# A small GpSimd memset placed ahead of each indirect row gather of the message loop, with its own one-column SBUF scratch tensor

A Trainium2 kernel in raw Bass, reviewed for correctness before it was run.

## The reference

~~~python
import numpy as np
import jax
import jax.numpy as jnp
def _softmax(x, axis=-1):
    return jax.nn.softmax(x, axis=axis)
def _gelu(x):
    return jax.nn.gelu(x, approximate=True)
def _silu(x):
    return jax.nn.silu(x)
def _sigmoid(x):
    return jax.nn.sigmoid(x)
def _layernorm(x, axis=-1, eps=1e-05):
    m = jnp.mean(x, axis=axis, keepdims=True)
    v = jnp.var(x, axis=axis, keepdims=True)
    return (x - m) / jnp.sqrt(v + eps)
def _scatter_add(tgt, idx, src, axis=0):
    return tgt.at[idx].add(src)
def _segment_sum(src, seg, n):
    return jax.ops.segment_sum(src, seg, n)
kernel_name = 'mk_gnn_preln_d1_gnn_r8_d8cb73'
def setup_inputs(seed: int=0):
    np.random.seed(seed)
    _w = jnp.asarray
    def _rec_inputs():
        import jax
        import jax.numpy as jnp
        _gk = jax.random.key(seed)
        x = -0.0001006 + 1 * jax.random.normal(jax.random.fold_in(_gk, 1), (12500, 48), jnp.float32)
        src = jax.random.randint(jax.random.fold_in(_gk, 2), (400000,), 0, 12500, jnp.int32)
        dst = jnp.minimum((12500 * jax.random.uniform(jax.random.fold_in(_gk, 3), (400000,)) ** 2.0).astype(jnp.int32), 99999)
        _o = jnp.argsort(dst, stable=True)
        src = src[_o]
        dst = dst[_o]
        edge_attr_32 = 0.000189758 + 1.00013 * jax.random.normal(jax.random.fold_in(_gk, 11), (400000, 32), jnp.float32)
        return (x, src, dst, edge_attr_32)
    x, src, dst, edge_attr_32 = _rec_inputs()
    def _L0_gnn_setup():
        import jax, jax.numpy as jnp
        import numpy as np
        N_NODES = 12500
        key = jax.random.key(seed)
        k1, k2, k3, k4, k5, k6 = jax.random.split(key, 6)
        node_dim, edge_dim, hidden = (48, 32, 128)
        E = 200000
        x = jax.random.normal(k1, (N_NODES, node_dim), dtype=jnp.float32)
        edge_index = jax.random.randint(k2, (2, E), 0, N_NODES, dtype=jnp.int64)
        edge_attr = jax.random.normal(k3, (E, edge_dim), dtype=jnp.float32)
        in_dim = 2 * node_dim + edge_dim
        s1 = 1.0 / np.sqrt(in_dim)
        s2 = 1.0 / np.sqrt(hidden)
        W1 = jax.random.uniform(k4, (in_dim, hidden), minval=-s1, maxval=s1, dtype=jnp.float32)
        b1 = jax.random.uniform(k5, (hidden,), minval=-s1, maxval=s1, dtype=jnp.float32)
        W2 = jax.random.uniform(k6, (hidden, node_dim), minval=-s2, maxval=s2, dtype=jnp.float32)
        b2 = jnp.zeros((node_dim,), dtype=jnp.float32)
        return {'x': x, 'edge_index': edge_index, 'edge_attr': edge_attr, 'W1': W1, 'b1': b1, 'W2': W2, 'b2': b2}
    _L0_gnn_all = _L0_gnn_setup()
    _L0_gnn_in = {k: v for k, v in _L0_gnn_all.items() if k in ('W1', 'b1', 'W2', 'b2')}
    del _L0_gnn_all
    return {'x': x, 'src': src, 'dst': dst, 'edge_attr_32': edge_attr_32, 'L0_gnn_W1': _L0_gnn_in['W1'], 'L0_gnn_b1': _L0_gnn_in['b1'], 'L0_gnn_W2': _L0_gnn_in['W2'], 'L0_gnn_b2': _L0_gnn_in['b2']}
def reference(x, src, dst, edge_attr_32, L0_gnn_W1, L0_gnn_b1, L0_gnn_W2, L0_gnn_b2):
    import jax
    import jax.numpy as jnp
    def _L0_gnn_ref(x, edge_index, edge_attr, W1, b1, W2, b2):
        import jax, jax.numpy as jnp
        import numpy as np
        N_NODES = 12500
        src, dst = (edge_index[0], edge_index[1])
        x_i = x[dst]
        x_j = x[src]
        tmp = jnp.concatenate([x_i, x_j, edge_attr], axis=1)
        h = jax.nn.relu(tmp @ W1 + b1)
        msg = h @ W2 + b2
        out = jax.ops.segment_sum(msg, dst, num_segments=N_NODES)
        return out
    edge_index = jnp.stack([src, dst])
    h = jnp.maximum(_layernorm(x, axis=-1), 0.0)
    x = x + _L0_gnn_ref(h, edge_index, edge_attr_32, L0_gnn_W1, L0_gnn_b1, L0_gnn_W2, L0_gnn_b2)
    return x
_drawn_inputs = setup_inputs
def setup_inputs(seed=0):
    import zlib
    import numpy as np
    out = dict(_drawn_inputs(seed))
    spreads = {'L0_gnn_b2': (0.0, 0.1)}
    factors = {}
    for name, (base, spread) in spreads.items():
        noise = np.random.default_rng([zlib.crc32(name.encode()), seed]).standard_normal(out[name].shape)
        drawn = base * np.exp(spread * noise) if base else spread * noise
        out[name] = jnp.asarray(drawn.astype(out[name].dtype))
    for name, factor in factors.items():
        out[name] = (out[name] * factor).astype(out[name].dtype)
    return out
~~~

## The kernel before

This version passed the check below.

Parts that the change does not touch are left out, as marked.

~~~python
from contextlib import ExitStack
import concourse.bass as bass
from concourse import mybir
F32 = mybir.dt.float32
I32 = mybir.dt.int32
F32R = mybir.dt.float32r
ALU = mybir.AluOpType
ACT = mybir.ActivationFunctionType
AX = mybir.AxisListType
ds = bass.ds
P = 128
BANK = 512
TILES = 4
SLOTS = 4
WIN = 48
EPS = 1e-5
PAD_NODE = 64
PERIOD = 8
BLOCKS = 9
RUN_PARTS = (6, 5)
PARTS = sum(RUN_PARTS)
LOW_BITS = 12
SPLIT_BITS = 6
WORD_SHIFT = 12
FIELD_SHIFT = 24
FIELD_MARK = 1 << FIELD_SHIFT + SPLIT_BITS - 1
HT_SLOTS = 4
EARLY = 16
EARLY_A = 32
EARLY_B = 8
EARLY_C = 24
FOLD = 4
LEAD = 4
STEP_TILES = (3, 3)
ROUND = len(STEP_TILES)
IDX_SLOTS = 2 * SLOTS
IDX_AHEAD = 3
ROUND_TILES = sum(STEP_TILES)
LEAD_TILES = LEAD // ROUND * ROUND_TILES
GATHER_TILES = PERIOD // ROUND * ROUND_TILES
CYCLE_TILES = GATHER_TILES + TILES
CYCLES = 108
EXTRA = 12
EXTRA_TILES = EXTRA // ROUND * ROUND_TILES
PAD_TILES = 7
COUNT_PIECES = 2 * PERIOD
ALL_TILES = EARLY * TILES + LEAD_TILES + CYCLES * CYCLE_TILES - TILES + EXTRA_TILES
def gnn(nc, x_rows, x_main, x_last, x_t, src_t, src_p, dst_t, dst_n, edge_t, w1, b1, w2, b2, out_t):
    feat, n_nodes = x_t.shape
    edge_feat, edge_cols = edge_t.shape
    hidden = w1.shape[1]
    n_tiles = edge_cols // P
    e_cols = TILES * P
    cycles = CYCLES
    groups = EARLY + LEAD + cycles * (PERIOD + 1) - 1 + EXTRA
    true_tiles = n_tiles - PAD_TILES
    n_edges = true_tiles * P
    items = cycles - 1
    fetched = LEAD + cycles * PERIOD + EXTRA
    early_tiles = EARLY * TILES
    p_cols = items * e_cols // P
    span = BLOCKS * P
    whole = feat * 2 // 3
    words = feat + whole
    runs = TILES * len(RUN_PARTS)
    full = n_nodes // P
    last = n_nodes - full * P
    node_tiles = full + 1
    padded = node_tiles * P
    chunk_tiles, units = 14, 7
    chunks = node_tiles // chunk_tiles
    e_row = 64
    k_rows = e_row + edge_feat
    h_rows = 2 * feat + 1
    late = 16
    late_groups = late + 2
    front = n_nodes * 95 // 100
    pieces = 5
    front_piece = front // pieces
    gen_cols, gen_k = 500, 5
    rounds = n_nodes // (gen_cols * gen_k)
    assert hidden == P and 0 < last < P and feat == WIN and k_rows <= P
    assert chunks * chunk_tiles == node_tiles and chunk_tiles == 2 * units
    assert n_tiles == ALL_TILES and cycles > EARLY + 5
    assert BLOCKS * PARTS >= node_tiles and RUN_PARTS[0] * words <= BANK and runs == PERIOD
    assert PERIOD == 2 * SLOTS and LEAD == SLOTS and early_tiles == EARLY_A + EARLY_B + EARLY_C
    assert rounds * gen_cols * gen_k == n_nodes and front_piece * pieces == front
    a_table = nc.dram_tensor("a_table", [padded, hidden], F32).ap()
    b_table = nc.dram_tensor("b_table", [padded, hidden], F32).ap()
    dst_row = nc.dram_tensor("dst_row", [P, n_tiles], F32).ap()
    key_row = nc.dram_tensor("key_row", [P, p_cols], F32).ap()
    base_row = nc.dram_tensor("base_row", [1, groups], F32).ap()
    ctx = ExitStack()
    with ctx:
        def sb(name, shape, dt=F32):
            return ctx.enter_context(nc.sbuf_tensor(name, shape, dt))
        def sem(name):
            return ctx.enter_context(nc.semaphore(name))
        nodes = sb("nodes", [P, padded])
        src_sb = sb("src_sb", [P, n_tiles], I32)
        dst_sb = sb("dst_sb", [P, n_tiles], I32)
        dst_rel = sb("dst_rel", [P, n_tiles])
        gath = sb("gath", [P, SLOTS, TILES, hidden])
        lhs = sb("lhs", [k_rows, SLOTS, e_cols])
        rhs = sb("rhs", [k_rows, SLOTS, hidden])
        onehot = sb("onehot", [P, IDX_SLOTS, STEP_TILES[0], WIN])
        deg = sb("deg", [WIN, SLOTS])
        deg_diag = sb("deg_diag", [P, 2, FOLD * WIN])
        sums = sb("sums", [P, FOLD * WIN])
        sums_p = sb("sums_p", [P, WIN])
        idx = sb("idx", [P, IDX_SLOTS, STEP_TILES[0]], I32)
        work = sb("work", [P, node_tiles * feat])
        h_tab = sb("h_tab", [P, BLOCKS * PARTS, words], F32R)
        early_c = sb("early_c", [P, EARLY_C, feat])
        early_stat = sb("early_stat", [P, 5, early_tiles])
        p_hot_sb = sb("p_hot", [P, 2 * chunk_tiles * 2 * feat], F32R)
        early_now = sb("early_now", [P, TILES, feat])
        p_h = sb("p_h", [P, TILES, feat])
        rhs_p = sb("rhs_p", [P, hidden])
        p_b2_deg = sb("p_b2_deg", [P, 2, feat])
        p_deg = sb("p_deg", [P, 1])
        key_sb = sb("key_sb", [P, 3, max(p_cols, chunk_tiles * whole // 2)])
        key_iota = sb("key_iota", [P, BLOCKS])
        part_from = sb("part_from", [P, PARTS + 1])
        sq_sb = sb("sq_sb", [P, 16, feat])
        stat = sb("stat", [P, 5, chunk_tiles])
        ident_r = sb("ident_r", [P, P], F32R)
        h_t = sb("h_t", [h_rows, HT_SLOTS, 2 * P], F32R)
        w_raw = sb("w_raw", [h_rows, 2, hidden])
        w_ab = sb("w_ab", [h_rows, 2, 2, hidden], F32R)
        w2_wide = sb("w2_wide", [hidden, P])
        b2_wide = sb("b2_wide", [P, P])
        ident = sb("ident", [P, P])
        ones_col = sb("ones_col", [P, 1])
        iota_gen = sb("iota_gen", [P, gen_cols])
        iota_part = sb("iota_part", [P, 1])
        base_f = sb("base_f", [1, groups])
        base_i = sb("base_i", [1, groups], I32)
        covered = sb("covered", [P, 1])
        counted = sb("counted", [P, COUNT_PIECES])
        flag = sb("flag", [1, 1], I32)
        late_min = sb("late_min", [1, 2])
        settled = sb("settled", [1, 1], I32)
        gen_idx = sb("gen_idx", [P, 2], I32)
        gen_dst = sb("gen_dst", [P, 2])
        gen_rel = sb("gen_rel", [P, gen_k])
        gen_off = sb("gen_off", [P, gen_k])
        gen_msg = sb("gen_msg", [P, feat])
        w2_sb, b2_bc = w2_wide[:, 0:feat], b2_wide[:, 0:feat]
        out_sb = nodes[0:feat, 0:n_nodes]
        half_stage = chunk_tiles * 2 * hidden
        ab_stage = nodes[:, 0:2 * half_stage].rearrange("p (b j t h) -> p b j t h", b=2, j=chunk_tiles, t=2)
        win_at = 2 * half_stage
        slot_cols = [STEP_TILES[u % ROUND] * P for u in range(SLOTS)]
        slot_at = [win_at + sum(slot_cols[0:u]) for u in range(SLOTS)]
        dst_bc = [nodes[e_row:e_row + WIN, slot_at[u]:slot_at[u] + slot_cols[u]] for u in range(SLOTS)]
        first_at = win_at + sum(slot_cols)
        first_node = nodes[e_row:e_row + WIN, first_at:first_at + groups]
        bc_at = first_at + groups
        base_bc = nodes[:, bc_at:bc_at + groups]
        early_at = bc_at + groups
        early_a = nodes[:, early_at:early_at + EARLY_A * feat].rearrange("p (t f) -> p t f", f=feat)
        gath_cols = gath[:].rearrange("p s t h -> p (s t h)")
        early_b = gath_cols[:, SLOTS * e_cols - EARLY_B * feat:SLOTS * e_cols].rearrange("p (t f) -> p t f", f=feat)
        assert EARLY_B * feat <= e_cols
        pack_low = (key_sb[:, 0:2, :].rearrange("p a c -> p (a c)")[:, 0:chunk_tiles * whole],
                    onehot[:].rearrange("p s t w -> p (s t w)")[:, 0:chunk_tiles * whole])
        spread_i = sq_sb[:].rearrange("p t f -> p (t f)")[:, 0:chunk_tiles * whole].rearrange(
            "p (j w) -> p j w", w=whole).bitcast(I32)
        h_pair = p_hot_sb[:].rearrange("p (b j f) -> p b j f", b=2, j=chunk_tiles)
        early_h = dst_sb[:, 0:early_tiles * feat].bitcast(F32).rearrange("p (t f) -> p t f", f=feat)
        early_parts = ((early_b, 0, EARLY_B), (early_a[:, 0:16, :], EARLY_B, 16), (early_a[:, 16:32, :], EARLY_B + 16, 16),
                       (early_c[:, 0:12, :], EARLY_B + EARLY_A, 12), (early_c[:, 12:24, :], EARLY_B + EARLY_A + 12, 12))
        held = EARLY_B + EARLY_A + 12
        p_dst_bc = nodes[e_row:e_row + WIN, 0:e_cols]
        dst_nat = dst_rel[:]
        gen_oh = h_tab[:].rearrange("p q f -> p (q f)")[:, 0:gen_k * gen_cols].rearrange("p (k c) -> p k c", k=gen_k)
        x_sb = work[:].rearrange("p (j f) -> p j f", f=feat)
        x_sb_i = x_sb.bitcast(I32)
        at = 0
        def part(cols):
            nonlocal at
            at += cols
            assert at <= node_tiles * feat
            return work[:, at - cols:at]
        p_hot = p_hot_sb[:, 0:2 * BLOCKS * P].rearrange("p (b i e) -> p b i e", b=2, i=BLOCKS)
        p_key = part(e_cols)
        assert e_cols <= chunk_tiles * feat
        p_sel = part(2 * PARTS * words).rearrange("p (b w j) -> p b w j", b=2, j=PARTS)
        p_words = part(TILES * words).rearrange("p (t w) -> p t w", t=TILES)
        p_words_i = p_words.bitcast(I32)
        p_low = part(TILES * whole).rearrange("p (t w) -> p t w", t=TILES).bitcast(I32)
        p_bits = part(TILES * whole).rearrange("p (t w) -> p t w", t=TILES).bitcast(I32)
        p_h_i = p_h[:].bitcast(I32)
        p_above = part((PARTS + 1) * TILES).rearrange("p (j t) -> p j t", t=TILES)
        p_mask = part(PARTS * TILES).rearrange("p (j t) -> p j t", t=TILES)
        p_lhs = part(e_cols)
        p_r = part(e_cols).rearrange("p (t h) -> p t h", t=TILES)
        p_onehot = part(TILES * WIN).rearrange("p (t w) -> p t w", t=TILES)
        inside = sq_sb[:].rearrange("p t f -> p (t f)").rearrange("p (b c) -> p b c", b=2)
        gen_z = gath[:, 0, 0, :]
        gen_b = gath[:, 1, 0, :]
        gen_a = gath[:, 2, 0, :]
        gen_zt = gath[:, 3, 0, :]
        ps = ctx.enter_context(nc.psum_tensor("ps", [P, 8, BANK], F32))
        ps_ab = ps[:, 0:4, :].rearrange("p s (j w) -> p s j w", j=2)
        ps_ht = ps[0:2 * feat, 4:6, 0:2 * P]
        ps_z = ps[:, 0:2, :]
        ps_sum = ps[:, 2, 0:FOLD * WIN]
        ps_out = ps[:, 3, 0:FOLD * WIN]
        ps_end = ps[:, 5, 0:FOLD * WIN]
        ps_sum_p = ps[:, 2, FOLD * WIN:(FOLD + 1) * WIN]
        ps_out_p = ps[0:feat, 3, FOLD * WIN:(FOLD + 1) * WIN]
        ps_cov = ps[0:1, 4, 0:1]
        ps_run = ps[:, 4:6, 0:RUN_PARTS[0] * words]
        ps_p = ps[:, 6, :]
        iota_ps = ps[:, 7, 0:WIN]
        key_iota_ps = ps[:, 7, WIN:WIN + BLOCKS]
        stores = ((0, 3), (3, 7))
        store_of = [k for k, (u0, u1) in enumerate(stores) for _ in range(u0, u1)]
        x_first, x_second, x_rest = sem("x_first"), sem("x_second"), sem("x_rest")
        x_tail, xt_in, pads_zero = sem("x_tail"), sem("xt_in"), sem("pads_zero")
        w_in, we_in, w2_in = sem("w_in"), sem("we_in"), sem("w2_in")
        dst_in, dst_nat_in, src_in = sem("dst_in"), sem("dst_nat_in"), sem("src_in")
        dst_float, dst_row_stored = sem("dst_float"), sem("dst_row_stored")
        tail_zero, ident_zero, ident_ready = sem("tail_zero"), sem("ident_zero"), sem("ident_ready")
        ones_ready, iota_ready, iota_copied = sem("ones_ready"), sem("iota_ready"), sem("iota_copied")
        base_step, base_ready, base_stored, base_spread = sem("base_step"), sem("base_ready"), sem("base_stored"), sem("base_spread")
        rel_ready, wide_ready = sem("rel_ready"), sem("wide_ready")
        first_ready, inside_step = sem("first_ready"), sem("inside_step")
        cov_summed, flag_ready = sem("cov_summed"), sem("flag_ready")
        settled_step, settled_ready = sem("settled_step"), sem("settled_ready")
        stat_step, var_ready, std_ready, rstd_ready = sem("stat_step"), sem("var_ready"), sem("std_ready"), sem("rstd_ready")
        h_ready, h_turned, ht_ready = sem("h_ready"), sem("h_turned"), sem("ht_ready")
        prod_ready, ab_ready = sem("prod_ready"), sem("ab_ready")
        b_stored = [[sem(f"b_stored{k}_{b}") for b in range(2)] for k in range(len(stores))]
        a_stored = [[sem(f"a_stored{k}_{b}") for b in range(2)] for k in range(len(stores))]
        idx_ready, hot_ready, hott_ready = sem("idx_ready"), sem("hot_ready"), sem("hott_ready")
        gathered = [sem(f"gathered{u}") for u in range(SLOTS)]
        loaded = [sem(f"loaded{u}") for u in range(SLOTS)]
        dst_loaded = [sem(f"dst_loaded{u}") for u in range(SLOTS)]
        z_lead, z_added, r_ready = sem("z_lead"), sem("z_added"), sem("r_ready")
        summed, sums_copied, b2_ready = sem("summed"), sem("sums_copied"), sem("b2_ready")
        end_folded, out_added = sem("end_folded"), sem("out_added")
        out_stored = sem("out_stored")
        g_idx_in, g_e_in, g_gathered = sem("g_idx_in"), sem("g_e_in"), sem("g_gathered")
        g_z, g_step, g_r, g_turned, g_rt = sem("g_z"), sem("g_step"), sem("g_r"), sem("g_turned"), sem("g_rt")
        g_prod, g_msg, g_hot, g_sum, g_acc = sem("g_prod"), sem("g_msg"), sem("g_hot"), sem("g_sum"), sem("g_acc")
        key_step, key_stored = sem("key_step"), sem("key_stored")
        hi_ready, lo_ready, wide_zero, w_hi_ready, w_lo_ready = sem("hi_ready"), sem("lo_ready"), sem("wide_zero"), sem("w_hi_ready"), sem("w_lo_ready")
        p_key_in, p_loaded, p_dst_in = sem("p_key_in"), sem("p_loaded"), sem("p_dst_in")
        p_hot_ready, p_run_done, p_above_ready, p_mask_ready = sem("p_hot_ready"), sem("p_run_done"), sem("p_above_ready"), sem("p_mask_ready")
        p_picked, p_h_ready, p_lhs_ready = sem("p_picked"), sem("p_h_ready"), sem("p_lhs_ready")
        p_dst_hot, p_dst_hot_t, p_r_ready = sem("p_dst_hot"), sem("p_dst_hot_t"), sem("p_r_ready")
        p_b2_ready, p_copied = sem("p_b2_ready"), sem("p_copied")
        p_out_added = sem("p_out_added")
        early_in, early_step, early_var = sem("early_in"), sem("early_step"), sem("early_var")
        early_rows = [sem(f"early_rows{q}") for q in range(5)]
        early_std, early_rstd, early_ready = sem("early_std"), sem("early_rstd"), sem("early_ready")
        early_kept = sem("early_kept")
        pack_step, packed, words_kept = sem("pack_step"), sem("packed"), sem("words_kept")
        ident_copied = sem("ident_copied")
        unpack_step, p_unpacked = sem("unpack_step"), sem("p_unpacked")
        waited = sem("waited")
        a_rows = a_table.rearrange("(j p) h -> p j h", p=P)
        b_rows = b_table.rearrange("(j p) h -> p j h", p=P)
        dst_flat = dst_row.rearrange("p t -> (p t)").unsqueeze(0)
        key_flat = key_row.rearrange("p t -> (p t)").unsqueeze(0)
        def group_of(k, it):
            if k < LEAD:
# ... lines 271 to 323 left out
        def _(sp):
# ... lines 325 to 377 left out
                if c == 5:
                    sp.dma_start(out_sb[:, win_at:bc_at], x_t[:, win_at:bc_at]).then_inc(xt_in, 16)
                    sp.wait_ge(key_step, 4)
                    sp.dma_start(key_row, key_sb[:, 2, 0:p_cols]).then_inc(key_stored, 16)
                    sp.wait_ge(dst_row_stored, 16)
                    sp.wait_ge(ones_ready, 3)
                    for k in range(SLOTS):
                        load_edges(k, 0, True)
                if c == 6:
                    sp.wait_ge(key_stored, 16)
                    sp.wait_ge(words_kept, 1)
                    load_key(0, 0, True)
            def load_a(k, it):
                g, u = group_of(k, it), k % SLOTS
                base = sp.value_load(base_i[0:1, ds(g, 1)], min_val=0, max_val=n_nodes - WIN)
                sp.dma_start(rhs[0:WIN, u, :], a_table[ds(base, WIN), :]).then_inc(loaded[u], 16)
            def store_front(k):
                part = slice(k * front_piece, (k + 1) * front_piece)
                if k == 0:
                    sp.wait_ge(settled_ready, 1)
                    sp.wait_ge(out_added, fetched - late)
                    sp.wait_ge(p_out_added, place_p(items - 1, 0) + 1)
                front_settled = sp.value_load(settled[0:1, 0:1], min_val=0, max_val=1)
                with sp.If(front_settled > 0):
                    sp.dma_start(out_t[:, part], out_sb[:, part]).then_inc(out_stored, 16)
                with sp.Else():
                    sp.nop()
            def load_tail(g, tile, z_before):
                if z_before is not None:
                    sp.wait_ge(summed, z_before)
                sp.dma_start(p_dst_bc, dst_flat[:, ds(tile * P, e_cols)].partition_broadcast(WIN)).then_inc(p_dst_in, 16)
                sp.dma_start(p_lhs[feat:e_row, :], edge_t[0:edge_feat // 2, ds(tile * P, e_cols)]).then_inc(p_loaded, 16)
                sp.dma_start(p_lhs[e_row + WIN:P, :], edge_t[edge_feat // 2:edge_feat, ds(tile * P, e_cols)]
                             ).then_inc(p_loaded, 16)
                base = sp.value_load(base_i[0:1, ds(g, 1)], min_val=0, max_val=n_nodes - WIN)
                sp.dma_start(rhs_p[e_row:e_row + WIN, :], a_table[ds(base, WIN), :]).then_inc(p_loaded, 16)
            def cycle(c, it, first=False, final=False, more=True):
                for j in range(PERIOD + EXTRA if final else PERIOD):
                    k = LEAD + c * PERIOD + j
                    if k >= SLOTS:
                        load_edges(k, it, False)
                        load_a(k, it)
                    if final and 0 <= j - 2 - EXTRA < pieces:
                        store_front(j - 2 - EXTRA)
                    if j == 0 and 0 < c <= EARLY:
                        load_tail(c - 1 + it, (c - 1 + it) * TILES, step_summed(c - 1, 6, it) if c > 1 else None)
                    if j == 4 and not first:
                        load_tail(p_group(c - 1, it), p_tile(c - 1, it),
                                  step_summed(c, 2, it) if c <= EARLY else step_summed(c - 1, 6, it))
                    if j == PERIOD - 2 and more:
                        load_key(c + 1, it)
            for k in range(len(stores)):
                sp.wait_ge(a_stored[k][0], 16 * ((chunks + 1) // 2))
                sp.wait_ge(a_stored[k][1], 16 * (chunks // 2))
            for k in range(SLOTS):
                load_a(k, 0)
            for b in (1, 0):
                for k in range(len(stores)):
                    sp.wait_ge(b_stored[k][b], 16 * ((chunks + 1 - b) // 2))
                sp.dma_start(out_sb[:, b * half_stage:(b + 1) * half_stage], x_t[:, b * half_stage:(b + 1) * half_stage]
                             ).then_inc(xt_in, 16)
            sp.wait_ge(words_kept, chunks)
            cycle(0, 0, first=True)
            cycle(1, 0)
            with sp.Fori(0, EARLY - 2) as it:
                cycle(2, it)
            cycle(EARLY, 0)
            cycle(EARLY + 1, 0)
            with sp.Fori(0, cycles - 4 - EARLY) as it:
                cycle(EARLY + 2, it)
            cycle(cycles - 2, 0, more=False)
            cycle(cycles - 1, 0, final=True, more=False)
            sp.wait_ge(flag_ready, 1)
            outside = sp.value_load(flag[0:1, 0:1], min_val=0, max_val=n_edges)
            with sp.If(outside > 0):
                sp.wait_ge(out_added, fetched)
                sp.wait_ge(p_out_added, items + EARLY)
                def load_tile(t):
                    sp.dma_start(gen_idx[:, 0:1], src_t[:, ds(t, 1)], allow_slow_non_contiguous=True).then_inc(g_idx_in, 16)
                    sp.dma_start(gen_idx[:, 1:2], dst_t[:, ds(t, 1)], allow_slow_non_contiguous=True).then_inc(g_idx_in, 16)
                    sp.dma_start(lhs[e_row:k_rows, 1, 0:P], edge_t[:, ds(t * P, P)]).then_inc(g_e_in, 16)
                load_tile(0)
                with sp.Fori(1, true_tiles) as t:
                    sp.wait_ge(g_acc, t * rounds)
                    sp.sem_inc(waited)
                    load_tile(t)
                sp.wait_ge(g_acc, true_tiles * rounds)
            with sp.Else():
                sp.wait_ge(out_added, fetched)
                sp.wait_ge(p_out_added, items + EARLY)
            sp.dma_start(out_t[:, front:n_nodes], out_sb[:, front:n_nodes]).then_inc(out_stored, 16)
            front_settled = sp.value_load(settled[0:1, 0:1], min_val=0, max_val=1)
            with sp.If(front_settled < 1):
                for k in range(pieces):
                    part = slice(k * front_piece, (k + 1) * front_piece)
                    sp.dma_start(out_t[:, part], out_sb[:, part]).then_inc(out_stored, 16)
            with sp.Else():
                sp.nop()
            sp.wait_ge(out_stored, 16 * (pieces + 1))
        @block.gpsimd
        def _(pool):
            nc.gpsimd.memset(x_sb[:, full, :], 0.0).then_inc(tail_zero, 1)
            nc.gpsimd.memset(ident[:], 0.0).then_inc(ident_zero, 1)
            pool.wait_ge(ident_zero, 1)
            nc.gpsimd.affine_select(out=ident[:], in_=ident[:], compare_op=ALU.not_equal, fill=1.0, base=0,
                                    pattern=[[-1, P]], channel_multiplier=1).then_inc(ident_ready, 1)
            nc.gpsimd.memset(ones_col[:], 1.0).then_inc(ones_ready, 1)
            nc.gpsimd.iota(iota_gen[:, 0:WIN], [[1, WIN]], base=0, channel_multiplier=0,
                           allow_small_or_imprecise_dtypes=True).then_inc(iota_ready, 1)
            nc.gpsimd.iota(iota_part[:], [[0, 1]], base=0, channel_multiplier=1,
                           allow_small_or_imprecise_dtypes=True).then_inc(iota_ready, 1)
            nc.gpsimd.iota(key_iota[:], [[P, BLOCKS]], base=0, channel_multiplier=1,
                           allow_small_or_imprecise_dtypes=True).then_inc(iota_ready, 1)
            nc.gpsimd.iota(part_from[:], [[span, PARTS + 1]], base=0, channel_multiplier=0,
                           allow_small_or_imprecise_dtypes=True).then_inc(iota_ready, 1)
            pool.wait_ge(early_in, 16)
            for q, (rows, first, count) in enumerate(early_parts):
                for t in range(count):
                    pool.indirect_dma_start(rows[:, t, :], None, x_rows, bass.IndirectOffsetOnAxis(
                        ap=src_sb[:, first + t:first + t + 1], axis=0)).then_inc(early_rows[q], 16)
            for k in range(len(stores)):
                pool.wait_ge(b_stored[k][0], 16 * ((chunks + 1) // 2))
                pool.wait_ge(b_stored[k][1], 16 * (chunks // 2))
            def gather_group(k, it):
                s, u, v = it * PERIOD + k, k % SLOTS, k % IDX_SLOTS
                pool.wait_ge(idx_ready, s + 1)
                if k >= SLOTS:
                    pool.wait_ge(summed, s - SLOTS + 1)
                pool.sem_inc(waited)
                for t in range(step_tiles(k)):
                    pool.indirect_dma_start(
                        gath[:, u, t, :], None, b_table,
                        bass.IndirectOffsetOnAxis(ap=idx[:, v, t:t + 1], axis=0)).then_inc(gathered[u], 16)
            for k in range(LEAD):
                if k == SLOTS - 1:
                    pool.wait_ge(early_ready, 1)
                gather_group(k, 0)
            with pool.Fori(0, cycles) as it:
                for k in range(LEAD, LEAD + PERIOD):
                    gather_group(k, it)
            for k in range(fetched - EXTRA, fetched):
                gather_group(k, 0)
            nc.gpsimd.iota(iota_gen[:, WIN:gen_cols], [[1, gen_cols - WIN]], base=WIN, channel_multiplier=0,
                           allow_small_or_imprecise_dtypes=True).then_inc(iota_ready, 1)
            nc.gpsimd.iota(gen_off[:], [[gen_cols, gen_k]], base=0, channel_multiplier=0,
                           allow_small_or_imprecise_dtypes=True).then_inc(iota_ready, 1)
            pool.wait_ge(flag_ready, 1)
            outside = pool.value_load(flag[0:1, 0:1], min_val=0, max_val=n_edges)
            with pool.If(outside > 0):
                pool.wait_ge(summed, fetched)
                with pool.Fori(0, true_tiles) as t:
                    pool.wait_ge(g_idx_in, 32 * (t + 1))
                    pool.sem_inc(waited)
                    pool.indirect_dma_start(gen_b, None, b_table, bass.IndirectOffsetOnAxis(
                        ap=gen_idx[:, 0:1], axis=0)).then_inc(g_gathered, 16)
                    pool.indirect_dma_start(gen_a, None, a_table, bass.IndirectOffsetOnAxis(
                        ap=gen_idx[:, 1:2], axis=0)).then_inc(g_gathered, 16)
            with pool.Else():
                pool.nop()
        @block.scalar
        def _(act):
            def root(c):
                act.wait_ge(var_ready, c + 1)
                nc.scalar.activation(stat[:, 3, :], stat[:, 2, :], ACT.Sqrt).then_inc(std_ready, 1)
            def keep_hi(c):
                act.wait_ge(h_ready, c + 1)
                if c >= 2:
                    act.wait_ge(h_turned, (c - 1) * units)
                nc.scalar.copy(h_pair[:, c % 2, :, 0:feat], x_sb[:, c * chunk_tiles:(c + 1) * chunk_tiles, :]).then_inc(hi_ready, 1)
            def keep_words(c):
                part = slice(c * chunk_tiles, (c + 1) * chunk_tiles)
                act.wait_ge(packed, c + 1)
                nc.scalar.copy(h_tab[:, part, 0:feat], x_sb[:, part, :])
                nc.scalar.copy(h_tab[:, part, feat:words], pack_low[c % 2].rearrange("p (j w) -> p j w", w=whole)
                               ).then_inc(words_kept, 1)
            def take_ht(n):
                act.wait_ge(h_turned, n + 1)
                if n >= HT_SLOTS:
                    act.wait_ge(prod_ready, n - HT_SLOTS + 1)
                nc.scalar.copy(h_t[0:2 * feat, n % HT_SLOTS, :], ps_ht[:, n % 2, :]).then_inc(ht_ready, 1)
            def take_ab(c, u):
                act.wait_ge(prod_ready, c * units + u + 1)
                if c >= 2:
                    act.wait_ge(b_stored[store_of[u]][c % 2], 16 * (c // 2))
                    act.wait_ge(a_stored[store_of[u]][c % 2], 16 * (c // 2))
                nc.scalar.copy(ab_stage[:, c % 2, 2 * u:2 * u + 2, :, :].rearrange("p j t h -> p j (t h)"),
                               ps_ab[:, (c * units + u) % 4, :, :]).then_inc(ab_ready, 1)
            act.dma_start(src_sb[:, 0:early_tiles], src_t[:, 0:early_tiles]).then_inc(early_in, 16)
            act.wait_ge(ident_ready, 1)
            nc.scalar.copy(ident_r[:], ident[:]).then_inc(ident_copied, 1)
            root(0)
            act.wait_ge(w_in, 80)
            nc.scalar.copy(w_ab[:, 0, :, :], w_raw[:]).then_inc(w_hi_ready, 1)
            keep_hi(0)
            take_ht(0)
            for c in range(chunks):
                for u in range(units):
                    if u == 1 and c + 1 < chunks:
                        root(c + 1)
                    if u == 3 and c + 1 < chunks:
                        keep_hi(c + 1)
                    if c * units + u + 1 < chunks * units:
                        take_ht(c * units + u + 1)
                    take_ab(c, u)
                    if u == units - 2 and c >= 4:
                        keep_words(c - 4)
                    if c == chunks - 1 and u == 0:
                        act.wait_ge(src_in, 32)
                        for s in range(LEAD + IDX_AHEAD):
                            nc.scalar.copy(idx[:, s, 0:step_tiles(s)], src_sb[:, ds(tile_of(s, 0), step_tiles(s))]
                                           ).then_inc(idx_ready, 1)
            act.wait_ge(iota_ready, 4)
            nc.scalar.copy(iota_ps, iota_gen[:, 0:WIN]).then_inc(iota_copied, 1)
            nc.scalar.copy(key_iota_ps, key_iota[:]).then_inc(iota_copied, 1)
            act.wait_ge(w2_in, 32)
            for k in range(len(stores)):
                act.wait_ge(b_stored[k][0], 16 * ((chunks + 1) // 2))
                act.wait_ge(b_stored[k][1], 16 * (chunks // 2))
                act.wait_ge(a_stored[k][0], 16 * ((chunks + 1) // 2))
                act.wait_ge(a_stored[k][1], 16 * (chunks // 2))
            act.wait_ge(rel_ready, kinds)
            act.wait_ge(first_ready, 1)
            def take_idx(k, it):
                s, u, n = it * PERIOD + k, k % IDX_SLOTS, step_tiles(k)
                if k >= IDX_SLOTS:
                    act.wait_ge(summed, s - IDX_SLOTS + 1)
                nc.scalar.copy(idx[:, u, 0:n], src_sb[:, ds(tile_of(k, it), n)]).then_inc(idx_ready, 1)
            def weigh_b2(k, it):
                s, u = it * PERIOD + k, k % SLOTS
                act.wait_ge(hott_ready, s + 1)
                if k >= 2 * FOLD:
                    act.wait_ge(summed, fold_summed(k - 2 * FOLD, it))
                act.sem_inc(waited)
                c0 = k % FOLD * WIN
                nc.scalar.activation(deg_diag[0:WIN, k // FOLD % 2, c0:c0 + WIN], ident[0:WIN, 0:WIN], ACT.Copy,
                                     scale=deg[:, u:u + 1]).then_inc(b2_ready, 1)
            def rectify(k, it):
                s, u = it * PERIOD + k, k % SLOTS
                act.wait_ge(z_added, s + 1)
                z = gath[:, u, 0:step_tiles(k), :]
                nc.scalar.activation(z, z, ACT.Relu).then_inc(r_ready, 1)
            def copy_sums(k, it, n=FOLD):
                act.wait_ge(summed, it * PERIOD + k + 1)
                nc.scalar.copy(sums[:, 0:n * WIN], ps_sum[:, 0:n * WIN]).then_inc(sums_copied, 1)
            def copy_sums_tail(k, it):
                act.wait_ge(summed, it * PERIOD + k + 1)
                nc.scalar.copy(sums_p[:], ps_sum_p).then_inc(p_copied, 1)
            def pick(r, c, it):
                n, t, q = c + it, r // 2, r % 2
                act.wait_ge(p_run_done, n * runs + r + 1)
                act.wait_ge(p_mask_ready, 2 * n + t // 2 + 1)
                if q == 0 and (t >= 2 or c):
                    act.wait_ge(p_h_ready, n * TILES + t - 1)
                act.sem_inc(waited)
                for j in range(RUN_PARTS[q]):
                    at_j = RUN_PARTS[0] * q + j
                    m = nc.scalar.activation(p_sel[:, t % 2, :, at_j], ps_run[:, q, j * words:(j + 1) * words], ACT.Copy,
                                             scale=p_mask[:, at_j, t:t + 1])
                m.then_inc(p_picked, 1)
            def keep_tail_h(place, turned):
                act.wait_ge(p_dst_hot_t, place + 1)
# ... lines 639 to 1338 left out
_INS = ["x_rows", "x_main", "x_last", "x_t", "src_t", "src_p", "dst_t", "dst_n", "edge_t", "w1", "b1", "w2", "b2"]
# ... lines 1340 to 1354 left out
def kernel(x, src, dst, edge_attr_32, L0_gnn_W1, L0_gnn_b1, L0_gnn_W2, L0_gnn_b2):
# ... lines 1356 to 1361 left out
    for name, a in zip(_INS, given):
        arrays[f"in_{name}"] = a
        args.append(nc.dram_tensor(f"in_{name}", a.shape, mybir.dt.from_np(a.dtype), kind="ExternalInput").ap())
    out = nc.dram_tensor("out_t", given[3].shape, F32, kind="ExternalOutput").ap()
# ... lines 1366 to 1369 left out
~~~

## The change

The change puts a short GpSimd instruction between consecutive indirect gathers, so that descriptor generation for `gath` is spaced out on the Pool queue. It allocates a private `[P, 1]` tensor `spacer` and clears it before every `indirect_dma_start` in `gather_group`. No other instruction uses `spacer`, so the semaphore protocol and the arithmetic stay as they were.

~~~diff
--- before.py
+++ after.py
@@ -136,8 +136,9 @@
         iota_part = sb("iota_part", [P, 1])
         base_f = sb("base_f", [1, groups])
         base_i = sb("base_i", [1, groups], I32)
         covered = sb("covered", [P, 1])
+        spacer = sb("spacer", [P, 1])
         counted = sb("counted", [P, COUNT_PIECES])
         flag = sb("flag", [1, 1], I32)
         late_min = sb("late_min", [1, 2])
         settled = sb("settled", [1, 1], I32)
@@ -504,8 +505,9 @@
                 if k >= SLOTS:
                     pool.wait_ge(summed, s - SLOTS + 1)
                 pool.sem_inc(waited)
                 for t in range(step_tiles(k)):
+                    nc.gpsimd.memset(spacer[:], 0.0)
                     pool.indirect_dma_start(
                         gath[:, u, t, :], None, b_table,
                         bass.IndirectOffsetOnAxis(ap=idx[:, v, t:t + 1], axis=0)).then_inc(gathered[u], 16)
             for k in range(LEAD):
~~~

## The check

The check is the build for the chip, then a run in the instruction-level simulator with its race detector on. The run must end, and the outputs must be finite and agree with the reference within bounds. The ways it can end:

A. it passes
B. a data race: two accesses to the same memory (SBUF, PSUM or DRAM) that nothing orders, a PSUM bank conflict among them
C. a semaphore race: a wait that different increments can meet, or an increment or clear that is not ordered with a wait and can change what the wait sees
D. deadlock or hang: instructions wait on each other for ever, whether the build finds the cycle, the simulator stops, or the run times out
E. NaN or inf turns up in an output or on the way
F. wrong values: finite, but they differ from the reference by more than the check allows
G. a read of memory that was never written or still holds another tile's data, or an access out of bounds
H. the build refuses the kernel: no space, an operand or instruction that the hardware rules do not allow, or a check of the builder such as low-precision accumulation
I. the chip stops the program with an error

## The review, before the run

**`spacer` against itself.** This is the place that deserves the least trust. The only accesses are the Pool writes `nc.gpsimd.memset(spacer[:], 0.0)`, and nothing reads the tensor. With `STEP_TILES = (3, 3)`, `step_tiles(k)` is 3, so each group issues three memsets with no wait between them.

There are 4 + 108·8 + 12 = 880 groups, hence 2640 memsets of the same bytes. None carries a `then_inc`, so no semaphore orders one after another. Groups are separated by `pool.wait_ge(idx_ready, s + 1)` and the `summed` wait, but neither signal comes from a memset.

The remaining order is Pool's own program order. The Trainium skill's GPSIMD Engine Reference says that core k serves partitions 16k to 16k+15 of every instruction and starts the next one after finishing its own share. Its stated hazard is a read of partitions that a different core wrote. Here each core only overwrites its own partitions, always with 0.0, so no stale value can be consumed.

The doubt is whether the race detector accepts write-after-write on one engine without a semaphore. The kernel does synchronise Pool's memset of `ident` with `pool.wait_ge(ident_zero, 1)`, but that is a read after a write. No visible line shows an unsynchronised same-engine overwrite being accepted. If the detector is strict, the second memset of the first group is where it reports.

**`idx` and `gath`.** The memset comes after both waits and `pool.sem_inc(waited)`, and before the DMA. Each gather is therefore issued no earlier than before, relative to `idx_ready` and `summed`. The slot guard `summed >= s - SLOTS + 1` is unchanged. Safe.

**Semaphore counts.** The memset increments nothing. `gathered[u]` still rises by 16 per gather, 48 per group, and `waited` rises once per group as before. No wait sees a different total. Safe.

**Deadlock.** The memset waits on nothing and no instruction waits on it. Pool issues later, but ACT, PE and SP wait on counts rather than times. `IDX_AHEAD` and the slot distances are unchanged. Safe.

**Timing effects.** VectorE and GpSimd share an SBUF port pair, so a memset may stall or be stalled. That changes durations only. Extra delay could expose a missing edge elsewhere, but every shown reuse is guarded by a semaphore. The added work of 2640 one-column memsets does not threaten termination.

**SBUF space.** Summing the declared tensors gives about 52,783 four-byte words per partition, or 211,132 bytes. The largest are `nodes` at 12,544 words, `h_tab` at 7,920, `work` at 4,704 and three edge tables of 3,132 each. Rounding each tensor to 32 bytes gives about 211,584. The skill's SBUF page leaves 224 − 16, or about 208 KiB. One more 32-byte slot reaches about 211,616 and fits with over 1 KB spare.

**Allocation shift.** `spacer` sits after `covered`, so `counted`, `flag`, `late_min` and later tensors move by a small multiple of 4 bytes. All are 4-byte types, so element alignment holds. The aliased views are built from named tensors, not absolute addresses.

**Operand rules.** An fp32 `[128, 1]` memset on GpSimd into SBUF is ordinary; `ones_col` is initialised by the same instruction on the same shape. PSUM is not involved.

**Uninitialised reads and numerics.** `spacer` is never read, so its contents cannot reach `out_t`. Message, sum and output arithmetic are untouched, as is the fallback path under `outside > 0`.

**Loop bodies.** The `Fori` body gains 24 instructions with static operands, so no new registers or dynamic addresses appear.

Every suspicion closes except the detector's view of repeated Pool overwrites. Program order on the same cores makes those harmless on the hardware described, and that tips the forecast narrowly.

Chances: A 0.56, B 0.37, C 0.01, D 0.01, E 0.005, F 0.01, G 0.01, H 0.02, I 0.005.

Forecast: A

## The result

The version failed with a data race.

~~~text
RaceCondition: Single-core race (core 0)
WRITE(spacer) without proper synchronization with prior op WRITE(spacer) which is Pool instruction #78, but this WRITE is only synchronized with Pool instructions through #9.
Prior Instruction I-2379 :  PL Memset out=[dt.float32@spacer_set:[[1, 128], [1, 1]]] mode=Const constant=0 
Current Instruction I-2383 :  PL Memset out=[dt.float32@spacer_set:[[1, 128], [1, 1]]] mode=Const constant=0 
~~~

## The repair

A later version passed the same check. Against the failing version:

~~~diff
--- before.py
+++ after.py
@@ -131,19 +131,19 @@
         w2_wide = sb("w2_wide", [hidden, P])
         b2_wide = sb("b2_wide", [P, P])
         ident = sb("ident", [P, P])
         ones_col = sb("ones_col", [P, 1])
         iota_gen = sb("iota_gen", [P, gen_cols])
         iota_part = sb("iota_part", [P, 1])
         base_f = sb("base_f", [1, groups])
         base_i = sb("base_i", [1, groups], I32)
         covered = sb("covered", [P, 1])
-        spacer = sb("spacer", [P, 1])
+        spacer = sb("spacer", [P, IDX_SLOTS, STEP_TILES[0]])
         counted = sb("counted", [P, COUNT_PIECES])
         flag = sb("flag", [1, 1], I32)
         late_min = sb("late_min", [1, 2])
         settled = sb("settled", [1, 1], I32)
         gen_idx = sb("gen_idx", [P, 2], I32)
         gen_dst = sb("gen_dst", [P, 2])
         gen_rel = sb("gen_rel", [P, gen_k])
         gen_off = sb("gen_off", [P, gen_k])
         gen_msg = sb("gen_msg", [P, feat])
@@ -256,19 +256,19 @@
         p_b2_ready, p_copied = sem("p_b2_ready"), sem("p_copied")
         p_out_added = sem("p_out_added")
         early_in, early_step, early_var = sem("early_in"), sem("early_step"), sem("early_var")
         early_rows = [sem(f"early_rows{q}") for q in range(5)]
         early_std, early_rstd, early_ready = sem("early_std"), sem("early_rstd"), sem("early_ready")
         early_kept = sem("early_kept")
         pack_step, packed, words_kept = sem("pack_step"), sem("packed"), sem("words_kept")
         ident_copied = sem("ident_copied")
         unpack_step, p_unpacked = sem("unpack_step"), sem("p_unpacked")
-        waited = sem("waited")
+        waited, spaced = sem("waited"), sem("spaced")
         a_rows = a_table.rearrange("(j p) h -> p j h", p=P)
         b_rows = b_table.rearrange("(j p) h -> p j h", p=P)
         dst_flat = dst_row.rearrange("p t -> (p t)").unsqueeze(0)
         key_flat = key_row.rearrange("p t -> (p t)").unsqueeze(0)
         def group_of(k, it):
             if k < LEAD:
                 return EARLY + k
             k -= LEAD
             c = min(k // PERIOD, cycles - 1)
@@ -498,21 +498,22 @@
                         ap=src_sb[:, first + t:first + t + 1], axis=0)).then_inc(early_rows[q], 16)
             for k in range(len(stores)):
                 pool.wait_ge(b_stored[k][0], 16 * ((chunks + 1) // 2))
                 pool.wait_ge(b_stored[k][1], 16 * (chunks // 2))
             def gather_group(k, it):
                 s, u, v = it * PERIOD + k, k % SLOTS, k % IDX_SLOTS
                 pool.wait_ge(idx_ready, s + 1)
                 if k >= SLOTS:
                     pool.wait_ge(summed, s - SLOTS + 1)
+                    pool.wait_ge(spaced, STEP_TILES[0] * (it * PERIOD + max(k - IDX_SLOTS + 1, 1)))
                 pool.sem_inc(waited)
                 for t in range(step_tiles(k)):
-                    nc.gpsimd.memset(spacer[:], 0.0)
+                    nc.gpsimd.memset(spacer[:, v, t:t + 1], 0.0).then_inc(spaced, 1)
                     pool.indirect_dma_start(
                         gath[:, u, t, :], None, b_table,
                         bass.IndirectOffsetOnAxis(ap=idx[:, v, t:t + 1], axis=0)).then_inc(gathered[u], 16)
             for k in range(LEAD):
                 if k == SLOTS - 1:
                     pool.wait_ge(early_ready, 1)
                 gather_group(k, 0)
             with pool.Fori(0, cycles) as it:
                 for k in range(LEAD, LEAD + PERIOD):
~~~

## Which parts matter

Each of these was run through the same check:

- only the part of the repair at lines 140 to 140 (from `spacer = sb("spacer", [P, 1])`) of the failing version: failed with a data race, as before
- only the part of the repair at lines 265 to 265 (from `waited = sem("waited")`) of the failing version: failed with a data race, as before
- the repair without its part at lines 140 to 140 (from `spacer = sb("spacer", [P, 1])`) of the failing version: was refused by the build ("IndexError: too many indices for AP: access pattern is 2-dimensional, but 3 were indexed /   line 1369, in kernel: gnn(nc, *args, out) /   line 478, in gnn: @block.gpsimd")
- the repair without its part at lines 507 to 509 (from `pool.sem_inc(waited)`) of the failing version: failed with a data race, as before

## Why

The fault is the unsignalled write inside the `t` loop of `gather_group`, `nc.gpsimd.memset(spacer[:], 0.0)`, on a tensor declared as `sb("spacer", [P, 1])`. Every call writes the same 128 partitions of the same column. The memset carries no `then_inc`, and no wait stands between it and the next memset of its group.

In code order, a group passes `pool.wait_ge(idx_ready, s + 1)`, from k = SLOTS on the `summed` wait, then `pool.sem_inc(waited)`. It then issues a memset and a gather three times over. Between two memsets of one group there is only an `indirect_dma_start`, which neither waits for the memset nor signals for it. The earliest such pair is t = 0 and t = 1 of the first group.

The tool names exactly this kind of pair. The prior operation and the current one are both `PL Memset` on `spacer_set`. The prior one is Pool instruction #78, while the current one is "only synchronized with Pool instructions through #9". The detector therefore does not take the earlier memset as complete merely because Pool has issued the later one. In this run issue order alone did not count as synchronization.

The repair has three working pieces in its part at lines 507 to 509 and the two declarations.

- `nc.gpsimd.memset(spacer[:, v, t:t + 1], 0.0).then_inc(spaced, 1)` gives each memset its own column and a completion signal.
- `sb("spacer", [P, IDX_SLOTS, STEP_TILES[0]])` supplies 8 × 3 = 24 columns, so the three writes of a group, and of any eight consecutive groups, touch different bytes.
- `pool.wait_ge(spaced, STEP_TILES[0] * (it * PERIOD + max(k - IDX_SLOTS + 1, 1)))` orders a reuse.

With s = 8·it + k, group s reuses the columns of group s − 8, whose last increment brings `spaced` to 3·(s − 7). For k ≥ 8 the wait asks for exactly that. At k = 8, it = 0, it asks for 3, the three memsets of group 0. For k = 4 to 7 it asks for 3·(8·it + 1), which is more than needed and already issued, so it cannot block for ever. Groups 0 to 3 skip the wait and write columns not yet used.

The part runs agree. Widening the tensor alone still races, because the old line still writes all of `spacer[:]`. Declaring `spaced` alone still races, because nothing uses it. The repair without lines 507 to 509 also still races. Without the wider shape, the three-index access is refused by the build. So the part at 507 to 509, taken as a whole, is necessary to this repair, and the wider shape is needed for it to build. The declaration of `spaced` is needed only so that its name exists; leaving it out was not run.

The repair supplies real order rather than hiding the access from the checker. No run splits the wait from the `then_inc`, and none keeps the `[P, 1]` tensor with a wait before each memset; that smaller form was not run. Deleting the memset and its tensor returns the version that passed. The message does not say which group the reported pair belongs to, nor why the credited instruction is #9.

## On a chip

Probably only the checker objects: the Trainium skill's GPSIMD Engine Reference has each core serve its own 16 partitions and start the next instruction after its own share, and its stated hazard is a read of another core's output. In the code nothing reads `spacer` and every write stores 0.0, so either order leaves the same bytes. No chip run is shown.

## The review in hindsight

The review named the right tensor, the right kind of pair and the missing `then_inc`, and it gave the race 0.37, but it chose A.

The step that went wrong is "Program order on the same cores makes those harmless on the hardware described, and that tips the forecast narrowly." It answered whether the bytes could come out wrong. The check asks whether something orders the two writes, with the race detector on. The review leaned, without support, towards a detector that waives an overwrite that does no harm.

Its own text held the counter-evidence. It had found "None carries a `then_inc`" and "No visible line shows an unsynchronised same-engine overwrite being accepted." It also quoted `pool.wait_ge(ident_zero, 1)`, where this passing kernel makes Pool wait on Pool's own earlier write, and set it aside as a read after a write. That line shows that the kernel does not rely on Pool's program order there. With no signal on the memset and no wait inside the `t` loop, nothing but issue order stood between one memset of a group and the next. The remaining sections on space, counts and deadlock were not contradicted by the run.

## What to carry to other kernels

When a GpSimd instruction is added only for timing, treat its scratch output as a real buffer: count how often the same bytes are written and find the wait or explicit drain that orders each overwrite after the last. Issue order on one engine did not satisfy this race detector, even for a write that nothing reads and that always stores the same constant. Widening the buffer does nothing while each write still covers all of it. Rotating columns, a completion increment on the write and a wait before reuse passed together.
